# A change to a kernel

A Trainium2 kernel in raw Bass. Each change is traced through the code before it is run; then its result is given, and at the end why.

## The inputs

From the reference program:

~~~python
kernel_name = 'mk_xattn_ffn_d2_seqx_r4_b0ce83'
~~~

The reference program's inputs, by name, type and shape:

~~~text
x: float32 [16, 128, 256]
ctx_768: float32 [16, 128, 192]
L0_xattn_ln1_g: float32 [256]
L0_xattn_ln1_b: float32 [256]
L0_xattn_ln2_g: float32 [192]
L0_xattn_ln2_b: float32 [192]
L0_xattn_Wq: float32 [256, 256]
L0_xattn_bq: float32 [256]
L0_xattn_Wk: float32 [192, 256]
L0_xattn_bk: float32 [256]
L0_xattn_Wv: float32 [192, 256]
L0_xattn_bv: float32 [256]
L0_xattn_Wo: float32 [256, 256]
L0_xattn_bo: float32 [256]
L0_ffn_slot_init: float32 [64, 256]
L0_ffn_slot_scale: float32 [64, 1]
L0_ffn_w1: float32 [128, 512]
L0_ffn_b1: float32 [128]
L0_ffn_w2: float32 [64, 128]
L0_ffn_b2: float32 [64]
L0_ffn_gru_wih: float32 [768, 256]
L0_ffn_gru_whh: float32 [768, 256]
L0_ffn_gru_bih: float32 [768]
L0_ffn_gru_bhh: float32 [768]
L0_ffn_wv: float32 [256, 256]
L0_ffn_bv: float32 [256]
L0_ffn_wo: float32 [256, 256]
L0_ffn_bo: float32 [256]
L0_ffn_tau: float32 [1]
L1_xattn_Wq: float32 [256, 256]
L1_xattn_bq: float32 [256]
L1_xattn_Wk: float32 [192, 256]
L1_xattn_bk: float32 [256]
L1_xattn_Wv: float32 [192, 256]
L1_xattn_bv: float32 [256]
L1_xattn_W1: float32 [256, 512]
L1_xattn_b1: float32 [512]
L1_xattn_W2: float32 [512, 256]
L1_xattn_b2: float32 [256]
L1_ffn_gate_w: float32 [8, 256]
L1_ffn_w13_weight: float32 [8, 1024, 256]
L1_ffn_w2_weight: float32 [8, 256, 512]
~~~

## The kernel

This version passes the check below. Parts that the changes do not touch are left out, as marked.

~~~python
from contextlib import ExitStack
import numpy as np
import concourse.bass as bass
from concourse import mybir
F32 = mybir.dt.float32
ALU = mybir.AluOpType
ACT = mybir.ActivationFunctionType
AXX = mybir.AxisListType.X
P = 128
B, S, D = 16, 128, 256
DC = 192
KD = D // P
GB = 4
GT = GB * S
NG = B // GB
# ... lines 16 to 31 left out
KEEP, KEEP_N = columns([
    ("ident", P), ("ones", P), ("ones_half", 2 * 32), ("head_mask", HT8), ("half_mask", 2),
    ("ln1_g", KD), ("ln1_b", KD), ("ln2_g", KD), ("ln2_b", KD), ("bq", KD), ("bv", KD),
    ("b1", 1), ("bih", 6), ("bhh", 6), ("fbv", KD), ("abq", KD), ("abk", KD), ("ab1", H1 // P), ("row_next", 1), ("hole_row", 1),
# ... lines 36 to 40 left out
FOLD, FOLD_N = columns([
    ("WqT", KD * D), ("WkT", KD * D), ("Wq", KD * D), ("Wo", KD * D), ("WvT", KD * D), ("Wv", KD * D),
    ("whh", KD * 3 * D), ("fwv", KD * D), ("fwoT", KD * D), ("slots", KD * NSLOT),
])
ROWS, ROWS_N = columns([
    ("bo", D), ("slot_scale", NSLOT), ("b2", NSLOT), ("tau", 1), ("fbo", D), ("abv", D), ("ab2", D),
])
def build(nc, x_d, ctx_d, ctxT_d, keep_d, fold_d, rows_d, experts_d, xh_d, out_d):
    with ExitStack() as stack:
# ... lines 50 to 53 left out
        ps = stack.enter_context(nc.psum_tensor("ps", [P, 8, 512], F32))
# ... lines 55 to 65 left out
        def kept(name, t=1):
            at, n = KEEP[name]
            v = keep[:, at:at + n]
            return v.rearrange("p (t n) -> p t n", t=t) if t > 1 else v
        def fold(name, t=KD):
            at, n = FOLD[name]
            return ring[:, at:at + n].rearrange("p (t n) -> p t n", t=t)
        def row(name):
            at, n = ROWS[name]
            return rows[:, at:at + n]
        assert FOLD_N <= 6 * 1024
        ident, ones = kept("ident"), kept("ones")
        qk = sb("qk", [P, KD, D])
        vo = sb("vo", [P, KD, D])
        vo_row = sb("vo_row", [P, D])
        q_col = sb("q_col", [P, KD])
        u_col = sb("u_col", [P, KD])
        w_col = sb("w_col", [P, KD])
        spread = sb("spread", [P, 2 * KD, P])
# ... lines 85 to 91 left out
        fvo_row = sb("fvo_row", [P, D])
        a, b, c, d, e, f, XT0, X0, XH0 = (carve(1024) for _ in range(9))
        KT, Q1, YT = (carve(1024).rearrange("p (t n) -> p t n", t=KD) for _ in range(3))
        X0, XH0 = (v.rearrange("p (t n) -> p t n", t=GB) for v in (X0, XH0))
# ... lines 96 to 103 left out
        C = split(a[:, 0:GB * DC], GB)
# ... lines 105 to 117 left out
        norms = ("xh", "ch", "xh2", "xh3", "xh4")
# ... lines 119 to 122 left out
        mark = sb("mark", [P, 1])
# ... lines 124 to 135 left out
        prob, masked, first, second, picked, sums, sums2, total, place, work = (v.rearrange("p (b e) -> p b e", b=B) for v in spare[:10])
# ... lines 137 to 154 left out
        assert KEEP["aW2"][0] + KEEP["aW2"][1] - at >= 2 * (ROW + D + 2 * INTER)
        XI = [keep[:, at + ROW * n:at + ROW * (n + 1)] for n in range(2)]
        at += 2 * ROW
        XIT = [keep[:, at + D * n:at + D * n + D].rearrange("p (k n) -> p k n", k=KD) for n in range(2)]
        at += 2 * D
        HA = [keep[:, at + INTER * n:at + INTER * n + INTER] for n in range(2)]
        HAT = [keep[:, at + INTER * n:at + INTER * n + INTER].rearrange("p (k n) -> p k n", k=INTER // P) for n in range(2, 4)]
        YO = [spare_ot[:, D * n:D * n + D] for n in range(2)]
        keep_in, fold_in, rows_in = sem("keep_in"), sem("fold_in"), sem("rows_in")
        keep_in2 = sem("keep_in2")
        x_in, c_in, y_in, stored = (sem(t) for t in ("x_in", "c_in", "y_in", "stored"))
        names = ("xh ch ch_pad xT_ps xT cT_ps cT q_ps q v_ps v s_ps nm p pT_ps pT o_ps "
                 "xh2 xT2_ps xT2 h_ps h lg_ps top ex al aT_ps aT si_ps gi gx_ps rz rz_act n_pre n_act sn sv_ps sv fo_ps x2 "
                 "xh3 xb xT3_ps xT3 k_ps k v1_ps v1 q1_ps q1 f_ps f y_ps xh4 xT4_ps xT4 gl_ps gl "
                 "kb sc_ps sub exp pt_ps pt ot_ps ot")
        names += "".join(f" var_{m} rs_{m}" for m in norms)
        s = {n: sem("s_" + n) for n in names.split()}
        fold_ps, fold_ok = sem("fold_ps"), sem("fold_ok")
        v1_zero, half_set = sem("v1_zero"), sem("half_set")
        blank_set, hot_ok, placed = sem("blank_set"), sem("hot_ok"), sem("placed")
        early_in, late_in = ([sem(f"expert_in{n}") for n in range(h * NE // 2, (h + 1) * NE // 2)] for h in range(2))
        weights_ok, weights_in, asked = sem("weights_ok"), sem("weights_in"), sem("asked")
        g_diff, g_exp, picks, counted, routed = (sem(t) for t in ("g_diff", "g_exp", "picks", "counted", "routed"))
        xi_in = [sem(f"xi_in{u}") for u in range(2)]
        xt_ps, xt, gu_ps, silu, act_ok, ha_ps, ha, y_ps, y_ok, picked_ok, no_ok, turns, added = (
            sem("e_" + t) for t in ("xt_ps", "xt", "gu_ps", "silu", "act_ok", "ha_ps", "ha", "y_ps", "y_ok", "picked_ok", "no_ok", "turns", "added"))
        x_g = x_d.rearrange("(g b) p d -> g p b d", b=GB)
        c_g = ctx_d.rearrange("(g b) p d -> g p b d", b=GB)
        x3_g, xh_g = (t.rearrange("(g b) p d -> g p b d", b=GB)
                       for t in (v[0:B * S, 0:D].rearrange("(b p) d -> b p d", b=B) for v in (out_d, xh_d)))
        LAST, UNITS = NG - 1, 2 * GB
        AHEAD = 4
        XT_PS, Y_PS = ps[:, 4, 0:D], [ps[:, 5 + u, 0:D] for u in range(2)]
        def tiles_of(eng, step):
            with eng.Fori(0, (NT - 3) // 2) as m:
                step(2 * m + 1, 1, m)
                step(2 * m + 2, 0, m + 1)
        def bank(k):
            return ps[:, k, :]
        def attend_bank(u):
            return 7 if u < UNITS - 1 else 0
        def halves(k):
            return ps[:, k:k + 2, :].rearrange("p t (h n) -> p (t h) n", h=2)
        block = stack.enter_context(nc.Block())
        @block.sync
# ... lines 200 to 208 stand in the diff
                sp.dma_start(YT, ctxT_d[m]).then_inc(y_in, 16)
            def store(n):
                sp.wait_ge(s["xh4"], n + 1)
                sp.dma_start(x3_g[n], X4[:, :, :]).then_inc(stored, 16)
                sp.dma_start(xh_g[n], XH4[:, :, :]).then_inc(stored, 16)
            rows_of(0, first=True)
            sp.dma_start(keep[:, 0:KEEP_A], keep_d[:, 0:KEEP_A]).then_inc(keep_in, 16)
            sp.dma_start(ring[:, 0:FOLD_N], fold_d).then_inc(fold_in, 16)
            sp.dma_start(rows[:, :], rows_d.partition_broadcast(P)).then_inc(rows_in, 16)
            sp.dma_start(keep[:, KEEP_A:KEEP_N], keep_d[:, KEEP_A:KEEP_N]).then_inc(keep_in2, 16)
            context_of(0, first=True)
            for n in range(NE // 2):
                sp.dma_start(experts[:, n * EXP_N:(n + 1) * EXP_N], experts_d[n]).then_inc(early_in[n], 16)
            with sp.Fori(0, LAST) as n:
                rows_of(n + 1)
                context_of(n + 1)
                store(n)
            sp.wait_ge(s["x2"], NG)
            for n in range(NE // 2):
                if n == NE // 2 - 2:
                    sp.wait_ge(s["q1_ps"], NG)
                if n == NE // 2 - 1:
                    sp.wait_ge(s["sc_ps"], UNITS * NG)
                sp.dma_start(experts[:, (NE // 2 + n) * EXP_N:(NE // 2 + n + 1) * EXP_N], experts_d[NE // 2 + n]).then_inc(late_in[n], 16)
            store(LAST)
            sp.wait_ge(weights_ok, 1)
            sp.dma_start(xh_d[0:B * S, D:ROW].rearrange("(b p) e -> p b e", b=B), prob).then_inc(weights_in, 16)
            sp.wait_ge(added, 16 * NT)
        @block.gpsimd
        def _(pool):
            def root(n, name):
                pool.wait_ge(s["var_" + name], n + 1)
                pool.tensor_tensor(var[name][:, :], var[name][:, :], minus_half[:, :], ALU.pow).then_inc(s["rs_" + name], 1)
            def roots_in(m):
                root(m, "xh")
                pool.memset(CH[:, :, DC:D], 0.0).then_inc(s["ch_pad"], 1)
                root(m, "ch")
            def spread_keys(n, u):
                bb, t = u // 2, u % 2
                if u == 0:
                    pool.wait_ge(s["k"], n + 1)
                if u >= 2:
                    pool.wait_ge(s["sc_ps"], UNITS * n + u - 1)
                pool.tensor_tensor(KB[u % 2], KT[:, t, bb * S:(bb + 1) * S].unsqueeze(1).broadcast_to([P, HT8, S]),
                                   kept("head_mask").unsqueeze(2).broadcast_to([P, HT8, S]), ALU.mult).then_inc(s["kb"], 1)
            def add_bias(n):
                pool.wait_ge(s["xh3"], n + 1)
                pool.tensor_tensor(X1[:, :, :], X1[:, :, :],
                                   row("ab2").unsqueeze(1).broadcast_to([P, GB, D]), ALU.add).then_inc(s["xb"], 1)
            pool.memset(minus_half[:, :], -0.5).then_inc(half_set, 1)
            pool.wait_ge(half_set, 1)
            pool.memset(blank[:, :], 0.0).then_inc(blank_set, 1)
            roots_in(0)
            pool.memset(V1[:, :, :, :], 0.0).then_inc(v1_zero, 1)
            pool.wait_ge(rows_in, 16)
            root(0, "xh2")
            root(0, "xh3")
            with pool.Fori(0, LAST) as n:
                spread_keys(n, 0)
# ... lines 268 to 276 stand in the diff
                root(n + 1, "xh3")
            for u in range(UNITS):
                spread_keys(LAST, u)
            add_bias(LAST)
            root(LAST, "xh4")
            def fetch(t, u):
                if not isinstance(t, int) or t >= 2:
                    pool.wait_ge(picked_ok, t - 1)
                    pool.wait_ge(xt_ps, t - 1)
                    pool.sem_inc(asked, 1)
                pool.indirect_dma_start(out=XI[u], out_offset=None, in_=xh_d,
                                        in_offset=bass.IndirectOffsetOnAxis(ap=row_in[u][:, 0:1], axis=0)).then_inc(xi_in[u], 16)
            def add(t, u):
                pool.wait_ge(y_ok, t + 3)
                if not isinstance(t, int) or t:
                    pool.wait_ge(added, 16 * t)
                pool.wait_ge(no_ok, t + 1)
                pool.sem_inc(turns, 1)
                pool.indirect_dma_start(out=out_d, out_offset=bass.IndirectOffsetOnAxis(ap=row_out[u][:, 0:1], axis=0),
                                        in_=YO[u], in_offset=None, compute_op=ALU.add).then_inc(added, 16)
            pool.wait_ge(stored, 32 * (NG + 1))
            pool.wait_ge(weights_in, 16)
            pool.wait_ge(routed, 1)
            for t in range(AHEAD + 1):
                fetch(t, t % 2)
            add(0, 0)
            with pool.Fori(0, (NT - 1 - AHEAD) // 2) as m:
                for t, u in ((2 * m + AHEAD + 1, 1), (2 * m + AHEAD + 2, 0)):
                    fetch(t, u)
                    add(t - AHEAD, u)
            for t in range(NT - AHEAD, NT):
                add(t, t % 2)
        @block.scalar
        def _(act):
            def rows_turned(m):
                act.wait_ge(s["xT_ps"], m + 1)
                act.copy(xT0, ps[:, 0:2, :]).then_inc(s["xT"], 1)
            def context_turned(m):
                act.wait_ge(s["cT_ps"], m + 1)
                act.copy(CT[:, 0, :], bank(2))
                act.copy(CT[:, 1, :], bank(7)).then_inc(s["cT"], 1)
            def query(m):
                act.wait_ge(s["q_ps"], m + 1)
                for t in range(KD):
                    ins = act.activation(Q[:, t, :], bank(1 + t), ACT.Identity, bias=q_col[:, t:t + 1], scale=kept("ln2_g")[:, t:t + 1])
                ins.then_inc(s["q"], 1)
# ... lines 323 to 392 left out
            act.wait_ge(fold_ok, 2)
# ... lines 394 to 405 left out
            with act.Fori(0, LAST) as n:
# ... lines 407 to 435 left out
            query1(LAST)
            for u in range(UNITS):
                exp1(LAST, u)
                probs1_turned(LAST, u)
            hidden1(LAST)
            rows4_turned(LAST)
# ... lines 442 to 469 left out
        def _(pe):
            def mm(out, pairs):
                for k, (w, m) in enumerate(pairs):
                    ins = pe.matmul(out, w, m, start=(k == 0), stop=(k == len(pairs) - 1))
                return ins
# ... lines 475 to 481 left out
            def turn_x(m):
                pe.wait_ge(s["xh"], m + 1)
                turn_rows(XH0, (0, 1)).then_inc(s["xT_ps"], 1)
# ... lines 485 to 488 left out
            def query(m):
                pe.wait_ge(s["xT"], m + 1)
                pe.wait_ge(s["cT"], m + 1)
                for h in range(KD):
                    ins = mm(bank(1 + h), [(qk[:, k, h * P:(h + 1) * P], xT0[:, k, :]) for k in range(KD)])
                ins.then_inc(s["q_ps"], 1)
            def value(m):
                pe.wait_ge(s["q"], m + 1)
                for t in range(GB):
                    ins = mm(halves(0)[:, t, :], [(CT[:, k, t * S:(t + 1) * S], vo[:, k, :]) for k in range(KD)])
                ins.then_inc(s["v_ps"], 1)
            def score(m):
                pe.wait_ge(s["q"], m + 1)
                for t in range(GB):
                    tok = slice(t * S, (t + 1) * S)
                    ins = mm(bank(2)[:, tok], [(Q[:, k, tok], CT[:, k, tok]) for k in range(KD)])
# ... lines 505 to 510 left out
            def attend(m):
                pe.wait_ge(s["pT"], m + 1)
                pe.wait_ge(s["v"], m + 1)
                for t in range(GB):
                    ins = mm(halves(0)[:, t, :], [(PT[:, t, :], V[:, t, :])])
                ins.then_inc(s["o_ps"], 1)
            def turn_x2(m):
                pe.wait_ge(s["xh2"], m + 1)
                turn_rows(XH0, (2, 0)).then_inc(s["xT2_ps"], 1)
            def hidden(m):
                pe.wait_ge(s["xT2"], m + 1)
                mm(bank(1), [(w1[:, k, :], xT0[:, k, :]) for k in range(KD)]).then_inc(s["h_ps"], 1)
            def logits(m):
                pe.wait_ge(s["h"], m + 1)
                for t in range(GB):
                    ins = mm(bank(2)[:, t * NSLOT:(t + 1) * NSLOT], [(HT[:, t * S:(t + 1) * S], kept("w2"))])
                ins.then_inc(s["lg_ps"], 1)
            def slot_inputs(m):
                pe.wait_ge(s["al"], m + 1)
# ... lines 530 to 532 left out
                for k in range(KD):
                    for t in range(GB):
                        at = (k * GB + t) * NSLOT
                        mm(bank(1)[:, at:at + NSLOT], [(XH0[:, t, k * P:(k + 1) * P], AL[:, t, :])])
                mm(bank(2)[:, 0:GB * NSLOT], [(ones, AL.rearrange("p t n -> p (t n)"))]).then_inc(s["si_ps"], 1)
            def gates(m):
                pe.wait_ge(s["aT"], m + 1)
                pe.wait_ge(s["gi"], m + 1)
                for g, o in enumerate((0, 2, 1)):
                    for h in range(KD):
                        at = (g * KD + h) * P
                        ins = mm(bank(o)[:, h * 256:(h + 1) * 256], [(kept("wih", KD)[:, k, at:at + P], GI[:, k, :]) for k in range(KD)])
                ins.then_inc(s["gx_ps"], 1)
            def slot_values(m):
                pe.wait_ge(s["sn"], m + 1)
                for h in range(2):
                    ins = mm(bank(0)[:, h * D:(h + 1) * D], [(SN[:, k, h * P:(h + 1) * P], fvo[:, k, :]) for k in range(KD)])
                ins.then_inc(s["sv_ps"], 1)
            def slot_outputs(m):
                pe.wait_ge(s["sv"], m + 1)
                for t in range(GB):
                    ins = mm(halves(1)[:, t, :], [(AT[:, t // 2, t % 2, :], SV[:, t // 2, :])])
                ins.then_inc(s["fo_ps"], 1)
            def key(n):
                pe.wait_ge(y_in, 16 * (n + 1))
                for h in range(KD):
                    ins = mm(bank(5 + h), [(kept("aWk", KD)[:, k, h * P:(h + 1) * P], YT[:, k, :]) for k in range(KD)])
# ... lines 560 to 563 left out
            def value1(n):
                pe.wait_ge(s["k"], n + 1)
                for t in range(GB):
                    ins = mm(halves(5)[:, t, :], [(YT[:, k, t * S:(t + 1) * S], kept("aWv", KD)[:, k, :]) for k in range(KD)])
                ins.then_inc(s["v1_ps"], 1)
            def query1(n):
                pe.wait_ge(s["xT3"], n + 1)
                for h in range(KD):
                    ins = mm(bank(3 + h), [(kept("aWq", KD)[:, k, h * P:(h + 1) * P], xT0[:, k, :]) for k in range(KD)])
                ins.then_inc(s["q1_ps"], 1)
            def score1(n, u, at=3, ahead=1):
                bb, t = u // 2, u % 2
                pe.wait_ge(s["kb"], UNITS * n + u + 1)
                if u >= ahead:
                    pe.wait_ge(s["sub"], UNITS * n + u + 1 - ahead)
                elif not u:
                    pe.wait_ge(s["q1"], n + 1)
                for h in range(2):
                    ins = mm(bank(at + h), [(Q1[:, t, bb * S:(bb + 1) * S], KB[u % 2][:, 4 * h:4 * h + 4, :].rearrange("p h n -> p (h n)"))])
                ins.then_inc(s["sc_ps"], 1)
# ... lines 584 to 592 left out
            def attend1(n, u):
                bb, t = u // 2, u % 2
                pe.wait_ge(s["pt"], UNITS * n + u + 1)
                if 0 < u < UNITS - 1:
                    pe.wait_ge(s["ot"], UNITS * n + u)
                for st in range(4):
                    out = ps[32 * st:32 * st + 32, attend_bank(u), :]
                    mm(out[:, 0:S], [(V1[:, bb, o, 32 * (4 * t + st):32 * (4 * t + st) + 32], PQ[u % 2][:, 2 * st + o, :]) for o in range(2)])
                    ins = mm(out[:, S:2 * S], [(kept("ones_half", 2)[:, o, :], PQ[u % 2][:, 2 * st + o, :]) for o in range(2)])
                ins.then_inc(s["ot_ps"], 1)
            def hidden1(n):
                for own in (slice(0, GT - S), slice(GT - S, GT)):
                    pe.wait_ge(s["ot"], UNITS * (n + 1) - (0 if own.stop == GT else 2))
                    for m in range(H1 // P):
                        ins = mm(bank(3 + m)[:, own], [(kept("aW1", KD)[:, k, m * P:(m + 1) * P], OT[:, k, own]) for k in range(KD)])
                        if own.stop == GT:
                            ins.then_inc(s["f_ps"], 1)
            def outputs1(n, half):
                if not half:
                    pe.wait_ge(s["f"], n + 1)
                for t in (2 * half, 2 * half + 1):
                    ins = mm(halves(3)[:, t, :], [(HF[:, k, t * S:(t + 1) * S], kept("aW2", H1 // P)[:, k, :]) for k in range(H1 // P)])
                if half:
                    ins.then_inc(s["y_ps"], 1)
            def turn_x4(n):
                pe.wait_ge(s["xh4"], n + 1)
                turn_rows(XH4, (3, 4)).then_inc(s["xT4_ps"], 1)
            def gate_logits(n):
                pe.wait_ge(s["xT4"], n + 1)
                for t in range(GB):
                    ins = mm(bank(7)[:, t * NE:(t + 1) * NE], [(xT1[:, k, t * S:(t + 1) * S], kept("gate", KD)[:, k, :]) for k in range(KD)])
                ins.then_inc(s["gl_ps"], 1)
            w1 = kept("w1", 4)
            pe.wait_ge(keep_in, 16)
            turn_x(0)
            turn_context(0)
            pe.wait_ge(fold_in, 16)
            WqT, WkT, Wq, Wo, WvT, Wv = (fold(t) for t in ("WqT", "WkT", "Wq", "Wo", "WvT", "Wv"))
            for m in range(KD):
                mm(ps[:, 3, m * D:(m + 1) * D], [(WqT[:, k, m * P:(m + 1) * P], WkT[:, k, :]) for k in range(KD)])
                mm(ps[:, 4, m * D:(m + 1) * D], [(WvT[:, k, m * P:(m + 1) * P], Wo[:, k, :]) for k in range(KD)])
                mm(ps[:, 5, m:m + 1], [(Wq[:, k, m * P:(m + 1) * P], kept("ln1_b")[:, k:k + 1]) for k in range(KD)])
                mm(ps[:, 5, 2 + m:3 + m], [(Wv[:, k, m * P:(m + 1) * P], kept("ln2_b")[:, k:k + 1]) for k in range(KD)])
                ins = mm(ps[:, 6, m * D:(m + 1) * D], [(fold("fwv")[:, k, m * P:(m + 1) * P], fold("fwoT")[:, k, :]) for k in range(KD)])
            ins.then_inc(fold_ps, 1)
            pe.wait_ge(fold_ok, 1)
# ... lines 639 to 649 stand in the diff
                ins = mm(ps[:, 4, m * NSLOT:(m + 1) * NSLOT], [(fold("whh")[:, k, m * P:(m + 1) * P], slots[:, k, :]) for k in range(KD)])
            ins.then_inc(fold_ps, 1)
            turn_probs(0)
            attend(0)
            pe.wait_ge(fold_ok, 3)
            key(0)
            turn_x2(0)
            hidden(0)
            logits(0)
            value1(0)
            slot_inputs(0)
            gates(0)
            slot_values(0)
            slot_outputs(0)
            turn_x3(0)
# ... lines 665 to 672 stand in the diff
                value(n + 1)
                turn_probs1(n, 0)
                score1(n, 2)
                turn_probs1(n, 1)
                attend1(n, 0)
                turn_probs(n + 1)
                score1(n, 3)
                attend(n + 1)
                turn_probs1(n, 2)
                attend1(n, 1)
                score1(n, 4)
                turn_probs1(n, 3)
                attend1(n, 2)
                score1(n, 5)
                turn_probs1(n, 4)
                turn_x2(n + 1)
                attend1(n, 3)
                score1(n, 6)
                turn_probs1(n, 5)
                attend1(n, 4)
                hidden(n + 1)
                score1(n, 7)
                logits(n + 1)
                turn_probs1(n, 6)
                attend1(n, 5)
                turn_probs1(n, 7)
                attend1(n, 6)
                attend1(n, 7)
                hidden1(n)
                slot_inputs(n + 1)
                outputs1(n, 0)
                gates(n + 1)
                outputs1(n, 1)
                key(n + 1)
                slot_values(n + 1)
                slot_outputs(n + 1)
                value1(n + 1)
                turn_x4(n)
                turn_x3(n + 1)
                gate_logits(n)
            query1(LAST)
            score1(LAST, 0, 3, 2)
            for u in range(UNITS):
                if u + 1 < UNITS:
                    score1(LAST, u + 1, 0 if u % 2 == 0 else 3, 2)
                turn_probs1(LAST, u)
                if u:
                    attend1(LAST, u - 1)
            attend1(LAST, UNITS - 1)
            hidden1(LAST)
            outputs1(LAST, 0)
            outputs1(LAST, 1)
            turn_x4(LAST)
            gate_logits(LAST)
            pe.wait_ge(picks, 1)
            flat = picked.rearrange("p b e -> p (b e)")
            mm(ps[:, 0, 0:B * NE], [(kept("upper"), flat)])
            mm(ps[:, 1, 0:B * NE], [(ones, flat)]).then_inc(counted, 1)
# ... lines 731 to 753 left out
                ins.then_inc(gu_ps, 1)
            def turn_act(t, u):
                pe.wait_ge(act_ok, t + 1)
                for k in range(INTER // P):
                    ins = turn(ps[:, 7, k * P:(k + 1) * P], HA[u][:, k * P:(k + 1) * P])
                ins.then_inc(ha_ps, 1)
            def down(t, u):
                at = pe.value_load(e_id[0:1, bass.ds(t, 1)], min_val=0, max_val=NE - 1) * EXP_N
                pe.wait_ge(y_ok, t + 1)
                pe.wait_ge(ha, t + 1)
                for k in range(INTER // P):
                    ins = pe.matmul(Y_PS[u], HAT[u][:, k, :], experts[:, bass.ds(at + 2 * KD * INTER + k * D, D)],
                                    start=(k == 0), stop=(k == INTER // P - 1))
                ins.then_inc(y_ps, 1)
            def step(t, u, half):
                turn_in(t + 2, u, half + 1)
                gate_up(t + 1, 1 - u)
                down(t - 1, 1 - u)
                turn_act(t, u)
            turn_in(0, 0, 0)
            turn_in(1, 1, 0)
            gate_up(0, 0)
            turn_in(2, 0, 1)
            gate_up(1, 1)
            turn_act(0, 0)
            tiles_of(pe, step)
            gate_up(NT - 1, 0)
            down(NT - 3, 0)
            turn_act(NT - 2, 1)
            down(NT - 2, 1)
            turn_act(NT - 1, 0)
            down(NT - 1, 0)
        @block.vector
        def _(dve):
            settle = dve.drain
            def spread_of(src, width, name, scale=1.0, eps=EPS):
                for t in range(GB):
                    dve.bn_stats(stat[name][:, t, :], src[:, t, 0:width])
                settle()
                for t in range(GB):
                    dve.bn_aggr(mv[name][:, t, :], stat[name][:, t, :])
                settle()
                dve.tensor_scalar(var[name][:, :], mv[name][:, :, 1], scale, eps, ALU.mult, ALU.add).then_inc(s["var_" + name], 1)
            def norm(n, src, out, width, name):
                dve.wait_ge(s["rs_" + name], n + 1)
                for t in range(GB):
# ... lines 800 to 811 stand in the diff
                dve.tensor_tensor(V, halves(0), vo_row[:, :].unsqueeze(1).broadcast_to([P, GB, D]), ALU.add).then_inc(s["v"], 1)
            def most(m):
                dve.wait_ge(s["s_ps"], m + 1)
                dve.tensor_reduce(nm[:, :], split(bank(2), GB), AXX, ALU.max)
                settle()
                dve.tensor_scalar(nm[:, :], nm[:, :], -float(D) ** -0.5, None, ALU.mult).then_inc(s["nm"], 1)
            def over_sum(m):
                dve.wait_ge(s["p"], m + 1)
                dve.reciprocal(sm[:, :], sm[:, :])
                settle()
            def add_attention(m):
                dve.wait_ge(s["o_ps"], m + 1)
                for t in range(GB):
                    dve.scalar_tensor_tensor(X0[:, t, :], halves(0)[:, t, :], sm[:, t:t + 1], X0[:, t, :], ALU.mult, ALU.add)
            def top(m):
                dve.wait_ge(s["lg_ps"], m + 1)
                dve.tensor_tensor(LG, split(bank(2)[:, 0:GB * NSLOT], GB), row("b2").unsqueeze(1).broadcast_to([P, GB, NSLOT]), ALU.add)
                settle()
                for t in range(GB):
                    dve.max(m8[:, t, :], LG[:, t, :])
                settle()
                for t in range(GB):
                    dve.match_replace(LK[:, t, :], m8[:, t, :], LG[:, t, :], NEG)
                dve.tensor_scalar(nm[:, :], m8[:, :, 0], inv_tau[:, 0:1], -1.0, ALU.mult, ALU.mult).then_inc(s["top"], 1)
                settle()
                dve.tensor_tensor(MK, LK, LG, ALU.is_lt)
            def shares(m):
                settle()
                dve.wait_ge(s["ex"], m + 1)
                dve.tensor_tensor(EX, EX, MK, ALU.mult)
                settle()
                dve.tensor_reduce(sm[:, :], EX, AXX, ALU.add)
                settle()
                dve.reciprocal(sm[:, :], sm[:, :])
                settle()
                dve.tensor_tensor(AL, EX, sm[:, :].unsqueeze(2).broadcast_to([P, GB, NSLOT]), ALU.mult).then_inc(s["al"], 1)
            def slot_inputs(m):
                dve.wait_ge(s["si_ps"], m + 1)
                dve.tensor_scalar(RW, bank(2)[:, 0:256], 1e-8, None, ALU.add)
                settle()
                dve.reciprocal(RW, RW)
                settle()
                dve.tensor_tensor(GI, split(bank(1), KD), RW.unsqueeze(1).broadcast_to([P, KD, 256]), ALU.mult).then_inc(s["gi"], 1)
            def per_batch(v):
                return v.rearrange("p (t n) -> p t n", t=GB)
# ... lines 857 to 865 left out
            def candidate(m):
                dve.wait_ge(s["rz_act"], m + 1)
                for k in range(KD):
                    dve.tensor_tensor(per_batch(NN[:, k, :]), per_batch(RZ[:, 0, k * 256:(k + 1) * 256]), for_batches(gh[:, 4 + k, :]), ALU.mult)
                settle()
                dve.tensor_tensor(NN, NN, split(bank(1), KD), ALU.add).then_inc(s["n_pre"], 1)
            def new_slots(m):
# ... lines 873 to 876 left out
                dve.tensor_tensor(DF, DF, split(RZ[:, 1, :], KD), ALU.mult)
                settle()
                dve.tensor_tensor(SN, DF, NN, ALU.add).then_inc(s["sn"], 1)
            def slot_values(m):
                dve.wait_ge(s["sv_ps"], m + 1)
                dve.tensor_tensor(SV, split(bank(0), 2), fvo_row[:, :].unsqueeze(1).broadcast_to([P, 2, D]), ALU.add).then_inc(s["sv"], 1)
            def add_slots(m):
                dve.wait_ge(s["fo_ps"], m + 1)
                dve.tensor_tensor(X1[:, :, :], X0, halves(1), ALU.add).then_inc(s["x2"], 1)
            def value1(n):
                dve.wait_ge(s["v1_ps"], n + 1)
                dve.wait_ge(v1_zero, 1)
                for t in range(GB):
                    for o in range(2):
                        half = lambda v: v.rearrange("p (h n) -> p h n", n=32)[:, :, o * HD:(o + 1) * HD]
                        ins = dve.tensor_tensor(half(V1[:, t, o, :]), half(halves(5)[:, t, :]), half(row("abv")), ALU.add)
                ins.then_inc(s["v1"], 1)
            def shift(n, u, at=3):
                sc = ps[:, at:at + 2, :].rearrange("p t (h n) -> p (t h) n", h=4)
                dve.wait_ge(s["sc_ps"], UNITS * n + u + 1)
                dve.tensor_reduce(mx[u % 2][:, :], sc, AXX, ALU.max)
                settle()
                if u >= 2:
                    dve.wait_ge(s["pt_ps"], UNITS * n + u - 1)
                dve.tensor_tensor(PP[u % 2], sc, mx[u % 2][:, :].unsqueeze(2).broadcast_to([P, HT8, S]), ALU.subtract).then_inc(s["sub"], 1)
            def divide(n, u):
                bb, t = u // 2, u % 2
                dve.wait_ge(s["ot_ps"], UNITS * n + u + 1)
                o = attend_bank(u)
                dve.reciprocal(rc[u % 2][:, :], bank(o)[:, S:2 * S])
                settle()
                dve.tensor_tensor(OT[:, t, bb * S:(bb + 1) * S], bank(o)[:, 0:S], rc[u % 2][:, :], ALU.mult).then_inc(s["ot"], 1)
            def add_outputs(n):
                dve.wait_ge(s["xb"], n + 1)
                dve.wait_ge(stored, 32 * (n + 1))
                dve.wait_ge(s["y_ps"], n + 1)
                dve.tensor_tensor(X4[:, :, :], X1[:, :, :], halves(3), ALU.add)
            def gate_logits(n):
                dve.wait_ge(s["gl_ps"], n + 1)
                dve.tensor_copy(gl[:, bass.ds(n * GB, GB), :], split(bank(7)[:, 0:GB * NE], GB)).then_inc(s["gl"], 1)
            norm_in(0)
            dve.wait_ge(rows_in, 16)
            dve.wait_ge(fold_in, 16)
            dve.wait_ge(keep_in, 16)
            dve.tensor_tensor(slots[:, :, :], fold("slots"), row("slot_scale").unsqueeze(1).broadcast_to([P, KD, NSLOT]), ALU.mult)
            dve.tensor_scalar(inv_tau[:, :], row("tau"), -1.0, None, ALU.mult)
            dve.tensor_copy(b_rz[:, :], kept("bhh"))
            settle()
            dve.tensor_tensor(inv_tau[:, :], inv_tau[:, :], row("tau"), ALU.max)
            settle()
            dve.tensor_scalar(inv_tau[:, :], inv_tau[:, :], 0.1, None, ALU.add)
            settle()
            dve.tensor_reduce(slot_mean[:, :], slots[:, :, :], AXX, ALU.add)
            dve.reciprocal(inv_tau[:, :], inv_tau[:, :])
            dve.tensor_tensor(b_rz[:, 0:4], b_rz[:, 0:4], kept("bih")[:, 0:4], ALU.add)
# ... lines 932 to 959 stand in the diff
            dve.tensor_copy(mark[:, :], w_col[:, 0:1]).then_inc(fold_ok, 1)
            over_sum(0)
            add_attention(0)
            settle()
            spread_of(X0, D, "xh2")
            norm(0, X0, XH0, D, "xh2")
            top(0)
            shares(0)
            slot_inputs(0)
            gates(0)
            candidate(0)
# ... lines 971 to 982 stand in the diff
                value(n + 1)
                shift(n, 2)
                divide(n, 0)
                over_sum(n + 1)
                shift(n, 3)
                add_attention(n + 1)
                divide(n, 1)
                settle()
                spread_of(X0, D, "xh2")
                shift(n, 4)
                norm(n + 1, X0, XH0, D, "xh2")
                divide(n, 2)
                shift(n, 5)
                divide(n, 3)
                shift(n, 6)
                divide(n, 4)
                shift(n, 7)
                top(n + 1)
                divide(n, 5)
                divide(n, 6)
                divide(n, 7)
                shares(n + 1)
                slot_inputs(n + 1)
                gates(n + 1)
                candidate(n + 1)
                new_slots(n + 1)
                add_outputs(n)
                slot_values(n + 1)
                settle()
                spread_of(X4, D, "xh4")
                add_slots(n + 1)
                settle()
# ... lines 1015 to 1022 stand in the diff
                    divide(LAST, u - 2)
            divide(LAST, UNITS - 2)
            divide(LAST, UNITS - 1)
            add_outputs(LAST)
            settle()
            spread_of(X4, D, "xh4")
            norm(LAST, X4, XH4, D, "xh4")
            gate_logits(LAST)
            settle()
            def over(v, n):
                return v.unsqueeze(2).broadcast_to([P, B, n])
            def ranks(v, n, before, out):
                one, two_ = (t[:, 0:B * n * n].rearrange("p (b e o) -> p b e o", b=B, e=n) for t in (cmp1, cmp2))
                other, own = v.unsqueeze(2).broadcast_to([P, B, n, n]), v.unsqueeze(3).broadcast_to([P, B, n, n])
                dve.tensor_tensor(one, other, own, ALU.is_gt)
                dve.tensor_tensor(two_, other, own, ALU.is_equal)
                settle()
                dve.tensor_tensor(two_, two_, kept(before, n).unsqueeze(1).broadcast_to([P, B, n, n]), ALU.mult)
                settle()
                dve.tensor_tensor(one, one, two_, ALU.add)
                settle()
                dve.tensor_reduce(out, one, AXX, ALU.add)
                settle()
            dve.tensor_reduce(g_max, gl[:, :, :], AXX, ALU.max)
            settle()
            dve.tensor_tensor(prob, gl[:, :, :], over(g_max, NE), ALU.subtract).then_inc(g_diff, 1)
            dve.wait_ge(g_exp, 1)
            dve.tensor_reduce(g_max, prob, AXX, ALU.add)
            settle()
            dve.reciprocal(g_max, g_max)
            settle()
            dve.tensor_tensor(prob, prob, over(g_max, NE), ALU.mult)
            settle()
            in_groups = lambda v: v.rearrange("p b (g e) -> p b g e", g=NGRP)
            dve.tensor_reduce(g_top, in_groups(prob), AXX, ALU.max)
            settle()
            ranks(g_top, NGRP, "before_group", r4)
            dve.tensor_scalar(g_ok, r4, float(NPICK), None, ALU.is_lt)
            settle()
            dve.tensor_tensor(in_groups(masked), in_groups(prob), g_ok.unsqueeze(3).broadcast_to([P, B, NGRP, NE // NGRP]), ALU.mult)
            settle()
            ranks(masked, NE, "before_expert", work)
            dve.tensor_scalar(picked, work, float(NPICK), None, ALU.is_lt).then_inc(picks, 1)
            dve.tensor_scalar(first, work, 0.0, None, ALU.is_equal)
            dve.tensor_scalar(second, work, 1.0, None, ALU.is_equal)
            settle()
            dve.tensor_tensor(prob, masked, picked, ALU.mult)
# ... lines 1070 to 1074 left out
            dve.tensor_tensor(prob, prob, over(w_sum, NE), ALU.mult).then_inc(weights_ok, 1)
# ... lines 1076 to 1091 left out
            dve.tensor_tensor(c88, kept("before_expert", NE), n_tiles.unsqueeze(1).broadcast_to([P, NE, NE]), ALU.mult)
# ... lines 1093 to 1096 left out
            dve.tensor_scalar(t_off, t_off, float(P), None, ALU.mult)
# ... lines 1098 to 1109 left out
            for k, which in enumerate((first, second)):
                dve.tensor_tensor(work, place, which, ALU.mult)
# ... lines 1112 to 1126 left out
            dve.tensor_scalar(hot_tile[:, :, 0, :], one_hot, kept("row_next"), None, ALU.mult)
            for k in range(NPICK):
                of_k = slice(k * B, (k + 1) * B)
                dve.tensor_tensor(hot_tile[:, of_k, 1, :], one_hot[:, of_k, :], kept("tile_start").unsqueeze(2).broadcast_to([P, B, NT]), ALU.mult)
# ... lines 1131 to 1138 left out
            dve.tensor_scalar(hole, ps[:, 2, 0:NT], 0.0, kept("hole_row"), ALU.is_equal, ALU.mult)
# ... lines 1140 to 1147 left out
            dve.tensor_copy(mark[:, :], w_sum[:, 0:1]).then_inc(routed, 1)
            def pick(t, u, half):
                dve.wait_ge(xi_in[u], 16 * (half + 1))
                dve.tensor_tensor(row_w8[u][:, :], tile_hot[:, bass.ds(t, 1), :].rearrange("p t e -> p (t e)"), XI[u][:, D:ROW], ALU.mult)
# ... lines 1152 to 1154 left out
            def gated(t, u):
                dve.wait_ge(silu, t + 1)
                dve.wait_ge(picked_ok, t + 1)
                dve.scalar_tensor_tensor(HA[u], HA[u], row_w[u][:, 0:1], ps[:, 2 * u + 1, :], ALU.mult, ALU.mult).then_inc(act_ok, 1)
# ... lines 1159 to 1195 left out
def kernel(**inputs):
# ... lines 1197 to 1204 left out
    keep = packed(KEEP, KEEP_N, {
        "ident": np.eye(P, dtype=np.float32), "ones": np.ones((P, P), np.float32), "ones_half": half,
        "head_mask": np.kron(np.eye(HT8, dtype=np.float32), np.ones((HD, 1), np.float32)),
        "half_mask": np.kron(np.eye(2, dtype=np.float32), np.ones((NSLOT, 1), np.float32)),
# ... lines 1209 to 1211 left out
        "upper": np.triu(np.ones((P, P), np.float32), 1),
        "before_group": np.tile(np.tril(np.ones((NGRP, NGRP), np.float32), -1).reshape(1, -1), (P, 1)),
        "before_expert": np.tile(np.tril(np.ones((NE, NE), np.float32), -1).reshape(1, -1), (P, 1)),
# ... lines 1215 to 1219 left out
        "bq": col(A("bq")), "bv": col(A("bv")), "b1": col(Fn("b1")), "bih": col(Fn("gru_bih")), "bhh": col(Fn("gru_bhh")),
        "fbv": col(Fn("bv")), "abq": col(L("bq")), "abk": col(L("bk")), "ab1": col(L("b1")),
    })
    fold = packed(FOLD, FOLD_N, {
        "WqT": tiles(A("Wq").T), "WkT": tiles(wide(A("Wk").T, D)), "Wq": tiles(A("Wq")), "Wo": tiles(A("Wo")),
        "WvT": tiles(wide(A("Wv").T, D)), "Wv": tiles(A("Wv")), "whh": tiles(Fn("gru_whh").T),
        "fwv": tiles(Fn("wv")), "fwoT": tiles(Fn("wo").T), "slots": tiles(Fn("slot_init").T),
    })
    rows = np.zeros((ROWS_N,), np.float32)
    for name, a in (("bo", A("bo")), ("slot_scale", Fn("slot_scale")), ("b2", Fn("b2")), ("tau", Fn("tau")),
                    ("fbo", Fn("bo")), ("abv", L("bv")), ("ab2", L("b2"))):
# ... lines 1231 to 1237 left out
    arrays = {"x": v["x"], "ctx": ctx, "ctxT": ctxT, "keep": keep, "fold": fold, "rows": rows, "experts": experts}
# ... lines 1239 to 1250 left out
~~~

## The check

Each version is built for the chip and then run in the instruction-level simulator with its race detector on. The run must end, and the outputs must be finite and agree with the reference within bounds. A version can fail by a data race, a semaphore race, a deadlock, NaN or inf, wrong values, a read of memory that it has not written, or a refusal by the build. The simulator fills memory that was never written with NaN and refuses most reads of bytes that still belong to an earlier tile. The race detector takes semaphore waits and drains, with what follows from them, as order. Queue order serves between TensorE's matmuls and transposes, except in the row-tile case below; on another engine it does not order a compute instruction's write after an earlier compute instruction's read, whatever the distance. It also counts as data races, when nothing orders them, two engines on one PSUM bank and 32-partition quadrant, reads included; two matmuls from different row tiles of one tiling mode into one bank and quadrant; and two Pool instructions in which different Q7 cores both read or both write the same 16 partitions, the cores being counted from each operand's start partition. A wait on an engine's compute instruction covers its earlier compute instructions. Most reads of SBUF or PSUM bytes last written under another tensor's name are refused, padding included.

## Change 1, to the kernel above

~~~diff
--- before.py
+++ after.py
@@ -200,9 +200,11 @@
         def _(sp):
             def rows_of(m, first=False):
                 if not first:
+                    sp.wait_ge(s["al"], m)
+                sp.dma_start(C, c_g[m]).then_inc(c_in, 16)
+                if not first:
                     sp.wait_ge(s["x2"], m)
                 sp.dma_start(X0, x_g[m]).then_inc(x_in, 16)
-                sp.dma_start(C, c_g[m]).then_inc(c_in, 16)
             def context_of(m, first=False):
                 if not first:
                     sp.wait_ge(s["v1_ps"], m)
@@ -268,9 +270,9 @@
                 roots_in(n + 1)
                 for u in range(1, 5):
                     spread_keys(n, u)
-                root(n + 1, "xh2")
                 spread_keys(n, 5)
                 spread_keys(n, 6)
+                root(n + 1, "xh2")
                 spread_keys(n, 7)
                 add_bias(n)
                 root(n, "xh4")
@@ -639,11 +641,11 @@
             pe.wait_ge(s["cT"], 1)
             for m in range(KD):
                 mm(ps[:, 7, m:m + 1], [(WkT[:, k, m * P:(m + 1) * P], u_col[:, k:k + 1]) for k in range(KD)])
-            mm(ps[:, 3, 0:D], [(spread[:, k, :], Wo[:, k, :]) for k in range(KD)]).then_inc(fold_ps, 1)
+            mm(ps[:, 0, 0:D], [(spread[:, k, :], Wo[:, k, :]) for k in range(KD)]).then_inc(fold_ps, 1)
             query(0)
             pe.wait_ge(keep_in2, 16)
             mm(ps[:, 6, 0:1], [(w1[:, 2 + k, :], slot_mean[:, k:k + 1]) for k in range(KD)])
-            mm(ps[:, 5, 0:D], [(spread[:, 2 + k, :], fold("fwoT")[:, k, :]) for k in range(KD)]).then_inc(fold_ps, 1)
+            mm(ps[:, 3, 0:D], [(spread[:, 2 + k, :], fold("fwoT")[:, k, :]) for k in range(KD)]).then_inc(fold_ps, 1)
             value(0)
             score(0)
             for m in range(6):
@@ -665,8 +667,8 @@
             with pe.Fori(0, LAST) as n:
                 query1(n)
                 turn_x(n + 1)
+                score1(n, 0)
                 turn_context(n + 1)
-                score1(n, 0)
                 query(n + 1)
                 score1(n, 1)
                 score(n + 1)
@@ -800,12 +802,13 @@
                     ins = dve.tensor_scalar(out[:, t, 0:width], src[:, t, 0:width], mv[name][:, t, 0:1], var[name][:, t:t + 1],
                                             ALU.subtract, ALU.mult)
                 ins.then_inc(s[name], 1)
-            def norm_in(m):
+            def norm_in(m, between=lambda: None):
                 dve.wait_ge(x_in, 16 * (m + 1))
                 spread_of(X0, D, "xh", 1.0 + EPS, EPS * EPS)
+                between()
+                norm(m, X0, XH0, D, "xh")
                 dve.wait_ge(c_in, 16 * (m + 1))
                 spread_of(C, DC, "ch")
-                norm(m, X0, XH0, D, "xh")
                 norm(m, C, CH, DC, "ch")
             def value(m):
                 dve.wait_ge(s["v_ps"], m + 1)
@@ -932,28 +935,28 @@
             settle()
             dve.tensor_scalar(slot_mean[:, :], slot_mean[:, :], 1.0 / NSLOT, None, ALU.mult)
             dve.wait_ge(fold_ps, 1)
+            dve.tensor_tensor(u_col[:, :], ps[:, 5, 0:KD], kept("bq"), ALU.add)
+            dve.tensor_tensor(w_col[:, :], ps[:, 5, 2:2 + KD], kept("bv"), ALU.add)
+            settle()
+            for k in range(KD):
+                dve.tensor_scalar(spread[:, k, :], ones, w_col[:, k:k + 1], None, ALU.mult)
+                dve.tensor_scalar(spread[:, 2 + k, :], ones, kept("fbv")[:, k:k + 1], None, ALU.mult)
+            settle()
+            dve.tensor_copy(mark[:, :], w_col[:, 0:1]).then_inc(fold_ok, 1)
             for m in range(KD):
                 dve.tensor_scalar(qk[:, m, :], ps[:, 3, m * D:(m + 1) * D], kept("ln1_g")[:, m:m + 1], None, ALU.mult)
                 dve.tensor_scalar(vo[:, m, :], ps[:, 4, m * D:(m + 1) * D], kept("ln2_g")[:, m:m + 1], None, ALU.mult)
             dve.tensor_copy(fvo[:, :, :], split(ps[:, 6, :], KD))
-            dve.tensor_tensor(u_col[:, :], ps[:, 5, 0:KD], kept("bq"), ALU.add)
-            dve.tensor_tensor(w_col[:, :], ps[:, 5, 2:2 + KD], kept("bv"), ALU.add)
-            settle()
-            for k in range(KD):
-                dve.tensor_scalar(spread[:, k, :], ones, w_col[:, k:k + 1], None, ALU.mult)
-                dve.tensor_scalar(spread[:, 2 + k, :], ones, kept("fbv")[:, k:k + 1], None, ALU.mult)
-            settle()
-            dve.tensor_copy(mark[:, :], w_col[:, 0:1]).then_inc(fold_ok, 1)
             dve.wait_ge(fold_ps, 2)
             dve.tensor_tensor(q_col[:, :], ps[:, 7, 0:KD], kept("ln2_g"), ALU.mult)
-            dve.tensor_tensor(vo_row[:, :], ps[:, 3, 0:D], row("bo"), ALU.add)
+            dve.tensor_tensor(vo_row[:, :], ps[:, 0, 0:D], row("bo"), ALU.add)
             settle()
             dve.tensor_copy(mark[:, :], w_col[:, 0:1]).then_inc(fold_ok, 1)
             value(0)
             most(0)
             dve.wait_ge(fold_ps, 4)
             dve.tensor_tensor(b1_col[:, :], ps[:, 6, 0:1], kept("b1"), ALU.add)
-            dve.tensor_tensor(fvo_row[:, :], ps[:, 5, 0:D], row("fbo"), ALU.add)
+            dve.tensor_tensor(fvo_row[:, :], ps[:, 3, 0:D], row("fbo"), ALU.add)
             dve.tensor_tensor(gh[:, :, :], ps[:, 4, 0:6 * NSLOT].rearrange("p (m n) -> p m n", m=6),
                               b_rz[:, :].unsqueeze(2).broadcast_to([P, 6, NSLOT]), ALU.add)
             settle()
@@ -971,12 +974,11 @@
             new_slots(0)
             slot_values(0)
             add_slots(0)
-            value1(0)
             settle()
             spread_of(X1, D, "xh3")
             norm(0, X1, XH3, D, "xh3")
             with dve.Fori(0, LAST) as n:
-                norm_in(n + 1)
+                norm_in(n + 1, lambda: value1(n))
                 shift(n, 0)
                 shift(n, 1)
                 most(n + 1)
@@ -1015,8 +1017,8 @@
                 spread_of(X1, D, "xh3")
                 norm(n, X4, XH4, D, "xh4")
                 norm(n + 1, X1, XH3, D, "xh3")
-                value1(n + 1)
                 gate_logits(n)
+            value1(LAST)
             for u in range(UNITS):
                 shift(LAST, u, 0 if u % 2 else 3)
                 if u >= 2:
~~~

### Trace

1. The hunks, in the diff's order.
- Sync `rows_of`: the load of `C` (in `a[:, 0:768]`) moves ahead of the load of `X0` and waits for `s["al"] >= m` instead of `s["x2"] >= m`.
- Pool: `root(n + 1, "xh2")` moves behind `spread_keys(n, 5)` and `spread_keys(n, 6)`. Semaphores: `var_xh2`, `rs_xh2`, `sc_ps`, `kb`.
- PE setup: the `bo` fold product goes to bank 0 instead of 3, and the `fbo` product to bank 3 instead of 5.
- PE loop: `score1(n, 0)` moves ahead of `turn_context(n + 1)`.
- DVE `norm_in`: a callback is added, and the norm of x moves ahead of the wait on `c_in`.
- DVE setup: `u_col`, `w_col`, `spread` and the first `fold_ok` increment move ahead of the writes of `qk`, `vo`, `fvo`. The reads of banks 3/5 become banks 0/3.
- DVE: `value1` moves into the next trip's `norm_in`, with `value1(LAST)` after the loop.

2. `C` load. For m = 1 it waits for `al >= 1`, which DVE raises in `shares(0)`. DVE read `C` in `norm_in(0)`, whose `norm(0, C, CH, ...)` ends in the increment of `s["ch"]`. DVE later waits on PE and ACT results that descend from it, and `al` is a later DVE increment, so it covers those reads. For m = 3 (LAST, as NG = 16/4 = 4) the value is `al >= 3`, from `shares(2)`. Do other views in `a` live past `al`? Lines 105 to 117 are left out, so this stays undecided. The `X0` load keeps `x2 >= m`.

3. Pool order. Could `spread_keys(n, 6)` wait for something that needs `xh2`? It waits for `sc_ps >= 8n + 5`, which is `score1(n, 4)`. That needs `kb >= 8n + 5` (`spread_keys(n, 4)`, issued before) and `sub >= 8n + 4` (`shift(n, 3)`). DVE issues `shift(n, 3)` before `spread_of(X0, D, "xh2")`. On PE, `turn_x2(n + 1)` stands after `score1(n, 5)`. `attend1(n, 1)` before `score1(n, 4)` needs `ot >= 8n + 1`, from `divide(n, 0)`, also ahead. In the printed lines no wait closes a cycle. `KB[0]` is rewritten only after score 4 has read it. With n = 0 the values are 5, 5 and 4; with n = 2 they are 21, 21 and 20.

4. PE setup, bank 0. `turn_x(0)` wrote banks 0 and 1, and ACT's `rows_turned(0)` reads them. PE then waits for `s["cT"] >= 1`. Whether ACT issues `rows_turned(0)` before `context_turned(0)` is in left-out lines. The next writer of bank 0 is `value(0)`, which waits for `s["q"] >= 1`. ACT's `query` reads `q_col`, so its order behind `act.wait_ge(fold_ok, 2)` matters. That increment follows DVE's read `dve.tensor_tensor(vo_row[:, :], ps[:, 0, 0:D], ...)` and a drain. The placement of ACT's wait against `query(0)` is in left-out lines, and nothing printed contradicts it.

5. PE setup, what `fold_ok >= 1` now covers. New DVE order: `dve.wait_ge(fold_ps, 1)`, then `u_col`, `w_col`, drain, the `spread` writes, drain, and `mark ... .then_inc(fold_ok, 1)`. Only then come
`dve.tensor_scalar(qk[:, m, :], ps[:, 3, ...])`, `vo[:, m, :]` from bank 4, and `fvo` from bank 6. Before the change all of these stood ahead of the increment.
PE's sequence is `pe.wait_ge(fold_ok, 1)`, `pe.wait_ge(s["cT"], 1)`, the bank 7 products, the bank 0 product with `fold_ps` to 2, then `query(0)`. `query(0)` waits for `s["xT"] >= 1` and `s["cT"] >= 1` and reads `qk[:, k, h * P:(h + 1) * P]`.
Is there any order from the `qk` writes to that read?

6. Testing it. The `fold_ok` increments are: 1 before the `qk` writes; 2 after `vo_row`; 3 later still. PE waits for `fold_ok` again only at `pe.wait_ge(fold_ok, 3)`, after `attend(0)`. The `xT` and `cT` increments are ACT's. Could ACT raise `cT` only after something that follows the `qk` writes? DVE's next event past them is `fold_ok` at 2, which requires `fold_ps >= 2`. PE raises that only after `s["cT"] >= 1`. So `cT` cannot wait for `fold_ok` 2 without a hang. No DVE increment stands between the `qk` writes and that point. Hence PE's read in `query(0)` and DVE's write of `qk` have no order on any schedule. The Trainium skill's overview says the engines are independent and order comes only through semaphores.

7. Same question for PSUM. After `query(0)` PE waits only for `keep_in2` and writes `ps[:, 6, 0:1]` and `ps[:, 3, 0:D]`. DVE reads bank 6 for `fvo` and bank 3 for `qk` after `fold_ok` 1, and nothing makes PE wait for those reads. Two engines meet in one bank and quadrant without order; the skill's PSUM page calls for a semaphore guard by bank × quadrant. These are further races of the same origin. `vo` is different: `value(0)` waits for `q`, presumably behind `fold_ok` 2, which covers the DVE writes.

8. Could it show as an unwritten read instead? `qk` has no earlier printed writer. DVE needs three 256-wide PSUM operations before `qk[:, 1, :]` exists, while PE has two small and one 256-wide product pair to run. The times are close, so an unwritten read depends on the schedule, whereas the absence of order does not.

9. PE loop. `score1(n, 0)` waits for `q1 >= n + 1` and `kb >= 8n + 1`. Pool issues `spread_keys(n, 0)` first in its trip, which closes the `kb` part. Whether ACT serves `q1` before `context_turned(n + 1)` is in lines 407 to 435, left out. If it did not, a hang would follow, but only after the setup.

10. `norm_in` and `value1`. `value1(n)` for n = 0 waits for `v1_ps >= 1`, and PE issues `value1(0)` in the setup. For n = 1 PE issued it at the end of trip 0. It runs before `shift(n, 0)`, so every `sub` increment covers the `V1` write, and `attend1(n, 0)` follows through `pt`. The reads of `V1` by `attend1(n - 1, 7)` were awaited in `divide(n - 1, 7)`. `value1(LAST)` precedes `shift(LAST, 0)`. This closes.

11. Weighing. The certain fault is met first, in setup: `qk` is published by a `fold_ok` increment that now precedes its writes. The reads of banks 3 and 6 lose their protection with it. A hang in the loop or an overlap in `a` would be later and is not shown. The forecast is a report of a data race, with an unwritten read of `qk` as the less likely form.

Verdict before the run: it fails with a data race (chance of passing: 3 in 100).

### Result

The version failed with a data race.

~~~text
RaceCondition: Single-core race (core 0)
READ(qk) without proper synchronization with prior op WRITE(qk) which is DVE instruction #43, but this READ is only synchronized with DVE instructions through #42.
Prior Instruction I-2147 : DVE TensorScalarPtr out=[dt.float32@qk_set:[[512, 128], [1, 256]]] in=[dt.float32@ps_set+1536:[[4096, 128], [1, 256]], dt.float32@keep_set+330:[[6517, 128], [1, 1]]] op0=AluOpType.mult reverse0=False op1=AluOpType.bypass reverse1=False apply_transpose=False is_tensor_scalar_addr=False is_scalar_tensor_tensor=False is_tensor_tensor_scan=False negate_second_output=False 
Current Instruction I-644 :  PE Matmult wait:S[s_cT]>=1 out=[dt.float32@ps_set+512:[[4096, 128], [1, 512]]] in=[dt.float32@experts_set+18432:[[24576, 128], [1, 512]], dt.float32@qk_set:[[512, 128], [1, 128]]] start_tensor_calc=True stop_tensor_calc=False tile_size=(128, 128) tile_position=(0, 0) 
~~~

## Trying a fix

Steps 5 and 6 found it: PE I-644, the `query(0)` matmul, reads `qk`; its order reaches DVE #42, while #43 (I-2147) writes `qk` behind `fold_ok` 1. Step 7's bank 3 and 6 writes need the same cure: a separate increment at `fvo`, awaited by PE before `query(0)`.

~~~diff
--- before.py
+++ after.py
@@ -171,4 +171,5 @@
         s = {n: sem("s_" + n) for n in names.split()}
         fold_ps, fold_ok = sem("fold_ps"), sem("fold_ok")
+        folded = sem("folded")
         v1_zero, half_set = sem("v1_zero"), sem("half_set")
         blank_set, hot_ok, placed = sem("blank_set"), sem("hot_ok"), sem("placed")
@@ -643,4 +644,5 @@
                 mm(ps[:, 7, m:m + 1], [(WkT[:, k, m * P:(m + 1) * P], u_col[:, k:k + 1]) for k in range(KD)])
             mm(ps[:, 0, 0:D], [(spread[:, k, :], Wo[:, k, :]) for k in range(KD)]).then_inc(fold_ps, 1)
+            pe.wait_ge(folded, 1)
             query(0)
             pe.wait_ge(keep_in2, 16)
@@ -947,5 +949,5 @@
                 dve.tensor_scalar(qk[:, m, :], ps[:, 3, m * D:(m + 1) * D], kept("ln1_g")[:, m:m + 1], None, ALU.mult)
                 dve.tensor_scalar(vo[:, m, :], ps[:, 4, m * D:(m + 1) * D], kept("ln2_g")[:, m:m + 1], None, ALU.mult)
-            dve.tensor_copy(fvo[:, :, :], split(ps[:, 6, :], KD))
+            dve.tensor_copy(fvo[:, :, :], split(ps[:, 6, :], KD)).then_inc(folded, 1)
             dve.wait_ge(fold_ps, 2)
             dve.tensor_tensor(q_col[:, :], ps[:, 7, 0:KD], kept("ln2_g"), ALU.mult)
~~~

The increment on the `fvo` copy covers all `qk` and `vo` writes and the DVE reads of banks 3, 4 and 6. DVE reaches it without waiting for PE again, so no cycle forms, and the `fold_ok` counts of 2 and 3 stay valid. One more semaphore is a small risk. The larger one is hidden: another view in `a` that outlives `al`, or an order in the left-out ACT lines that the loop's new sequence contradicts. Chance of passing: 77 in 100.

The patched version passed the check.

The run confirms the cure: PE now waits for `folded`, whose increment follows the `qk`, `vo` and `fvo` lines; the patched version was not run on a chip. The early start of the bank 7 and bank 0 products is kept. `query(0)` gives up overlap with the `vo` and `fvo` writes, which it does not read. A wait for `fold_ok` at 2 there would also serve, but would hold it for DVE's work on those products too. The loop hunks were not tested alone.

## Why change 1 failed

The deciding rule is the checker's demand that order between engines come from semaphore waits; the Trainium skill's overview agrees that engines synchronize only through semaphores. Before the change the `qk`, `vo` and `fvo` lines stood ahead of the first `fold_ok` increment, with a drain between, so PE's one wait covered them. A chip could be harmed: PE may read stale `qk`, and the unguarded bank accesses may collide (not run).

The trace in hindsight. Steps 5 and 6 decided it, and their conclusion holds. Step 6 rules out an order through `cT` only. `query(0)` waits for `xT` as well, and PE raises `fold_ps` to 2 before that wait, so the printed lines alone do not exclude an ACT that raises `xT` after `fold_ok` 2. The reported race does exclude it. Step 7's second fault, banks 3 and 6, is real by the code but not the reported pair; the patched version orders both banks by its wait for `folded`. The waits in step 3 recount to 5, 5, 4 and 21, 21, 20.

Steps 2, 4 and 9 left doubts on unprinted lines: other views in `a`, ACT's order around bank 0, and `q1` against `context_turned`. The patched version keeps all three edits, so the check finds no fault in them there. For step 4 the pass says more. `folded` does not cover DVE's later read of bank 0, and `value(0)` overwrites that bank after waiting for `q`. Since no race was reported, ACT's `query(0)` very likely stands behind its wait for `fold_ok` 2. That also supports step 7's "presumably behind `fold_ok` 2", although `vo` is now covered by `folded` as well. Step 8's timing stays an estimate.

To carry over. When a semaphore increment is moved earlier past writes or PSUM reads, list every consumer that relied on that count for them, and check that its first read or overwrite is still ordered after them, by a wait for a later count, by another semaphore raised after them, or through a chain of other waits.
